# A change to a kernel

A Trainium2 kernel in raw Bass. Each change is traced through the code before it is run; then its result is given, and at the end why.

## The inputs

From the reference program:

~~~python
kernel_name = 'mk_xattn_ffn_d1_seqx_r2_a49de9'
~~~

The reference program's inputs, by name, type and shape:

~~~text
x: float32 [2, 2048, 512]
ctx_768: float32 [2, 77, 384]
L0_xattn_Wq: float32 [512, 512]
L0_xattn_Wk: float32 [384, 512]
L0_xattn_Wv: float32 [384, 512]
L0_xattn_Wo: float32 [512, 512]
L0_xattn_bo: float32 [512]
L0_ffn_gate_w: float32 [8, 512]
L0_ffn_w1: float32 [8, 512, 2048]
L0_ffn_w2: float32 [8, 2048, 512]
~~~

## The kernel

This version passes the check below. Parts that the changes do not touch are left out, as marked.

~~~python
import concourse.bass as bass
from concourse import mybir
from concourse.alu_op_type import AluOpType as ALU
from contextlib import ExitStack
import math
F32 = mybir.dt.float32
F32R = mybir.dt.float32r
BF16 = mybir.dt.bfloat16
U32 = mybir.dt.uint32
ACT = mybir.ActivationFunctionType
AX = mybir.AxisListType
P = 128
B, S, D = 2, 2048, 512
H, HD = 8, 64
J, CK = 77, 384
E, F = 8, 2048
CAP = 2 * S // E
KD, KC, KF = D // P, CK // P, F // P
# ... lines 19 to 24 left out
WC = NCH * P
# ... lines 26 to 32 left out
ROUNDS = 15
NV = 5
GC = E // 2
SC, OC = HALF + GC, D // 2 + GC
def xattn_expert_choice(nc, x, ctx, wq, wk, wv, wo, bo, gate_w, w1, w2, out):
    xn2_rows = nc.dram_tensor("xn2_rows", (B * S, D), F32, kind="Internal").ap()
    x_blk = x.rearrange("b (n t p) d -> (b n) p t d", t=TPB, p=P)
# ... lines 40 to 43 left out
    with top:
# ... lines 45 to 62 left out
        ident = fixed("ident", [P, P])
# ... lines 64 to 89 left out
        XB = put("XB", 135168, [P, 2, TPB, D])
        XN = put("XN", 151552, [P, TPB, D])
        xTh = put("xTh", 155648, [P, TPB, D], F32R)
        xTl = put("xTl", 159744, [P, TPB, D], F32R)
        st1 = fixed("st1", [P, TPB, 6])
        mv1 = fixed("mv1", [P, TPB, 2])
        rs1 = fixed("rs1", [P, TPB])
        ve1 = fixed("ve1", [P, TPB])
        nb1 = fixed("nb1", [P, TPB])
# ... lines 99 to 115 left out
        ps = top.enter_context(nc.psum_tensor("ps", [P, 8, 512], F32))
# ... lines 117 to 141 left out
        gw_sb = put("gw_sb", 166912, [E, D])
        wq_sb = w1_raw[:, 1]
        wk_sb, wv_sb = w2_raw[:, 0, 0:KC], w2_raw[:, 1, 0:KC]
        wo_sb = put("wo_sb", 0, [P, KD, 2 * OC])
        wol = put("wol", 0, [P, KD, 2 * OC], F32R)
        woh = nc.alloc_sbuf_tensor_at("woh", [P, KD, 2 * OC], F32R, offset=w_at)
        vxc = nc.alloc_sbuf_tensor_at("vxc", [P, KD, B, J], F32, offset=w_at + 8320)
# ... lines 149 to 151 left out
        ctxT = put("ctxT", 172032, [P, KC, B, J])
        wqT = put("wqT", 143360, [P, KD, D])
        kx = put("kx", 128640, [P, B, KD, PAIR])
        vxh = put("vxh", 108160, [P, B, KD, WC], F32R)
# ... lines 156 to 160 left out
        c_vx = sem("c_vx")
# ... lines 162 to 165 left out
        e_kv = sem("e_kv")
        p_wqT = sem("p_wqT")
        e_wqT = [sem(f"e_wqT{i}") for i in range(2)]
        p_fold = sem("p_fold")
        e_vxh, e_vxl, e_woh, e_wol, e_boh, e_bol = (sem(f"e_{n}") for n in "vxh vxl woh wol boh bol".split())
        e_hi = sem("e_hi")
        e_lo = sem("e_lo")
        WQ_BANKS = (0, 1, 4, 5)
# ... lines 174 to 180 stand in the diff
                src = ps[:, fold_bank(n):fold_bank(n) + 2, 0:HALF]
                hi, lo = (t[:, b, c, :].rearrange("p (h j) -> p h j", h=2)[:, :, 0:HALF] for t in (AH, AL))
# ... lines 183 to 186 left out
        d_x = [sem(f"d_x{i}") for i in range(2)]
# ... lines 188 to 190 left out
        (v_st1, v_mv1, g_ve1, g_rs1, g_nb1, a_xn, p_xT, a_xTh, v_xTl, p_s, v_nmax, a_exp, v_rec, g_prob,
         p_tails, p_pT, a_tails, v_tails, a_pTh, v_pTl, p_o, v_x1, v_lg, g_nm2, a_sq2, g_var2, g_ve2, g_rs2, g_nb2, a_xn2, g_ring,
         g_sd, v_gmax, v_gsub, a_gexp, v_grec, v_gate) = (sem(n) for n in (
             "v_st1 v_mv1 g_ve1 g_rs1 g_nb1 a_xn p_xT a_xTh v_xTl p_s v_nmax a_exp v_rec g_prob "
             "p_tails p_pT a_tails v_tails a_pTh v_pTl p_o v_x1 v_lg g_nm2 a_sq2 g_var2 g_ve2 g_rs2 g_nb2 a_xn2 g_ring "
             "g_sd v_gmax v_gsub a_gexp v_grec v_gate").split())
        g_bo, e_gsum, e_gmean, e_gcen, e_gbo, e_gdiag, p_gwT, e_gwT, e_gw, e_gwl, p_woT, e_woT, p_wog = (
            sem(n) for n in ("g_bo e_gsum e_gmean e_gcen e_gbo e_gdiag p_gwT e_gwT e_gw e_gwl p_woT e_woT "
# ... lines 199 to 201 left out
        def gate_w_cols():
            return gwT[:].rearrange("p k (h e) -> p k h e", h=2)
# ... lines 204 to 212 stand in the diff
                             ).then_inc(d_wo, 16)
            sp.wait_ge(g_bo, 1)
# ... lines 215 to 217 left out
            sp.dma_start(XB[:, 1], x_blk[1]).then_inc(d_x[1], 16)
        def pool_setup(pool):
            pool.memset(ident[:], 0.0).then_inc(c_zero, 1)
            pool.wait_ge(c_zero, 1)
            pool.affine_select(out=ident[:], in_=ident[:], compare_op=ALU.not_equal, fill=1.0, base=0,
# ... lines 223 to 234 left out
            pool.memset(head0[:, 0:J].bitcast(F32), 1.0).then_inc(c_const, 1)
            pool.memset(head0[:, J:P].bitcast(F32), 0.0).then_inc(c_const, 1)
# ... lines 237 to 243 left out
            pool.iota(part_iota[:], pattern=[[0, 1]], base=0, channel_multiplier=1,
                      allow_small_or_imprecise_dtypes=True).then_inc(c_const, 1)
# ... lines 246 to 300 stand in the diff
                        pe.wait_ge(d_wo, 32)
                    else:
                        pe.wait_ge(e_woT, 2)
                    for c in (n - 1, n):
                        for k in range(KD):
                            d0 = k * P + k // 2 * GC
                            last = nc.tensor.transpose(ps[:, 6 + c % 2, k * P:(k + 1) * P],
                                                       wo_sb[:, c, d0:d0 + P], ident[:])
                    last.then_inc(p_woT, 1)
            for last in terms:
                pass
            last.then_inc(p_wog, 1)
        def pe_fold(pe, n, terms=None):
            kind, b, c = folds[n]
            if n not in (0, 1, 2, NA, NA + 1, NA + 2):
                pe.wait_ge(e_lo, n - 2)
            if kind == "A":
                for t in range(KD):
                    last = nc.tensor.matmul(ps[:, fold_bank(n) + t // 2, (t % 2) * PAIR:(t % 2 + 1) * PAIR],
                                            wqT[:, t, c * P:(c + 1) * P], kx[:, b, t, :], start=True, stop=True)
                    if terms:
                        next(terms)
            else:
                lo, hi = c * P, (c + 1) * P
                ts = [t for t in range(KD) if t * PAIR < hi and (t + 1) * PAIR > lo]
                for h in range(2):
                    dst, cols = ps[:, fold_bank(n) + h, 0:OC], slice(h * OC, (h + 1) * OC)
                    if c == 0:
                        nc.tensor.matmul(dst, head0[:], bo_h[:, cols], start=True, stop=False)
                        nc.tensor.matmul(dst, head0[:], bo_l[:, cols], start=False, stop=False)
                    for t in ts:
                        xh, xl = (v[:, b, t, lo:hi] for v in (vxh, vxl))
                        wh, wl = (w[:, t, cols] for w in (woh, wol))
                        nc.tensor.matmul(dst, xh, wh, start=(c > 0 and t == ts[0]), stop=False)
                        nc.tensor.matmul(dst, xh, wl, start=False, stop=False)
                        last = nc.tensor.matmul(dst, xl, wh, start=False, stop=(t == ts[-1]))
            last.then_inc(p_fold, 1)
        def act_fold(act, n):
            act.wait_ge(p_fold, n + 1)
            src, hi, _ = fold_bufs(n)
            nc.scalar.activation(hi, src, ACT.Copy).then_inc(e_hi, 1)
        def dve_fold(dve, n):
            dve.wait_ge(e_hi, n + 1)
            src, hi, lo = fold_bufs(n)
            nc.vector.tensor_tensor(lo, src, hi.bitcast(F32), ALU.subtract).then_inc(e_lo, 1)
        def vx_block(t_vx, n):
            t, h = divmod(n, 2)
            col = t * PAIR + h * J
            return t_vx[h * HD:(h + 1) * HD, :, t, col:col + J], vxc[h * HD:(h + 1) * HD, t, :, :]
        def main_cols(t_wo, c):
            return t_wo[:, c].rearrange("p (h d) -> p h d", h=2)[:, :, 0:D // 2]
        def wo_gate_cols(t_wo):
            return t_wo[:].rearrange("p c (h d) -> p c h d", h=2)[:, :, :, D // 2:OC]
        def wo_gate_sums():
            return ps[:, 6, 0:KD * E].rearrange("p (c h e) -> p c h e", c=KD, h=2)
        def act_setup(act):
            act.dma_start(gw_sb[:], gate_w).then_inc(d_gw, 16)
            act.dma_start(bo_b, bo.unsqueeze(0).broadcast_to([E, D])).then_inc(d_gw, 16)
# ... lines 359 to 367 stand in the diff
                if n == 0:
                    act.wait_ge(e_gwT, 1)
                    for b in range(B):
                        nc.scalar.activation(gate_cols(AH, b), gate_w_cols(), ACT.Copy).then_inc(e_gw, 1)
                    act.wait_ge(e_kv, 2)
                    act.wait_ge(c_vx, 1)
                to, src = vx_block(vxh, n)
                nc.scalar.activation(to, src, ACT.Copy).then_inc(e_vxh, 1)
# ... lines 376 to 381 stand in the diff
            for c in range(KD):
                nc.scalar.activation(main_cols(woh, c), main_cols(wo_sb, c), ACT.Copy).then_inc(e_woh, 1)
            act.wait_ge(p_wog, 1)
            nc.scalar.activation(wo_gate_cols(woh), wo_gate_sums(), ACT.Copy).then_inc(e_woh, 1)
# ... lines 386 to 389 left out
        def dve_setup(dve):
            nc.vector.memset(kx[:], 0.0)
            dve.wait_ge(p_ctxT, 1)
            nc.vector.tensor_copy(ctxT[:].rearrange("p c b j -> p (c b j)"),
                                  ps[:, 0, 0:KC * B * J]).then_inc(e_ctxT, 1)
            dve.wait_ge(d_gw, 32)
            nc.vector.tensor_reduce(gw_sum[:], gw_sb[:], AX.X, ALU.add).then_inc(e_gsum, 1)
            dve.wait_ge(e_gsum, 1)
# ... lines 398 to 407 stand in the diff
            nc.vector.tensor_reduce(bo_gate[:], bo_b, AX.X, ALU.add).then_inc(e_gbo, 1)
            dve.wait_ge(e_gbo, 2)
            dve.wait_ge(g_bo, 1)
            nc.vector.tensor_scalar(bo_m[0:E, :].rearrange("e (h d) -> e h d", h=2)[:, :, D // 2:OC],
                                    ident[0:E, 0:E].rearrange("e (h f) -> e h f", h=2), bo_gate[:], None,
# ... lines 413 to 416 left out
            for t in range(KD):
                for h in range(2):
                    src = ps[h * HD:(h + 1) * HD, 2 + t // 2,
                             (t % 2) * B * J:(t % 2 + 1) * B * J].rearrange("p (b j) -> p b j", b=B)
                    last = nc.vector.tensor_scalar(kx[h * HD:(h + 1) * HD, :, t, h * J:(h + 1) * J], src,
                                                   -HD ** -0.5, None, ALU.mult)
            last.then_inc(e_kv, 1)
# ... lines 424 to 433 stand in the diff
                dve_fold(dve, n)
                if n in (1, 3):
                    dve.wait_ge(p_woT, n // 2 + 1)
                    nc.vector.tensor_copy(woT[:, n, :], ps[:, 7, :]).then_inc(e_woT, 1)
                if n == 1:
                    dve.wait_ge(e_gw, B)
                    for b in range(B):
# ... lines 441 to 449 stand in the diff
                        nc.vector.tensor_tensor(to, src, hi.bitcast(F32), ALU.subtract).then_inc(e_vxl, 1)
        PR = put("PR", 163840, [P, TPB, H, J])
# ... lines 452 to 455 left out
        rows_in = [t[:].rearrange("p b t d -> p (b t) d") for t in (XB, XR)]
# ... lines 457 to 478 left out
        def tile_scores(t):
            return ps[:, 2 * t:2 * t + 2, 0:HALF].rearrange("p s (h j) -> p s h j", j=J)
# ... lines 481 to 489 left out
            return ps[:, 4 + 2 * t:6 + 2 * t, 0:D // 2]
# ... lines 491 to 497 stand in the diff
             "s_vals h_hot h_used h_found h_fsum h_idx").split())
        SLOTS = 4
        GATED = NBLK // B + 1
        CHOICE = GATED + (ROUNDS + 1) // SLOTS
        def at(i, n):
            return isinstance(i, int) and i == n
        def probs_at(i):
            return (last_pTh, last_pTl) if at(i, NBLK) else (block_pTh, block_pTl)
        def round_at(i, slot):
            if not isinstance(i, int):
                return None
            k = (i - GATED) * SLOTS + slot - 2
            return k if 0 <= k < ROUNDS else None
        def choice(bank):
            inside, sums = ps[:, bank, 128:128 + E * NT], ps[:, bank, 256:256 + E * NT]
            return inside, sums, ps[:, bank, 384:384 + E * CAND], ps[:, bank, 416:416 + NV * CT]
        BANK = (3, 7)
# ... lines 515 to 539 left out
        def dve_round(dve, b, k):
            n = b * ROUNDS + k + 1
            if k == 0:
                dve.wait_ge(v_gate, (b + 1) * (NBLK // B))
                if b == 0:
                    nc.vector.memset(chain[:], 1.0)
                    link(nc.vector.memset(hit[:, 0, 0, 0:1], 0.0))
                    nc.vector.memset(chain[:, :, 0:1], 0.0)
                for m in range(CAND):
                    nc.vector.memset(bits[:, :, m:m + 1], 2.0 ** (32 * m - 95))
                nc.vector.memset(threshold(b, 0), 0.0).then_inc(s_init, 1)
                dve.wait_ge(s_init, b + 1)
            else:
                dve_narrow(dve, b, k - 1)
                dve.wait_ge(s_thr, n - 1)
                dve.wait_ge(s_bits, n - 1)
            nc.vector.tensor_tensor(u32(cand), each_cand(threshold(b, k).bitcast(U32)), u32(bits), ALU.bitwise_or).then_inc(s_cand, 1)
            dve.wait_ge(s_cand, n)
            shape = [P, E, CAND, NT]
            nc.vector.tensor_tensor(hit[:], probs[:, b].unsqueeze(2).broadcast_to(shape),
                                    cand[:].unsqueeze(3).broadcast_to(shape), ALU.is_ge).then_inc(s_hit, 1)
            nc.vector.tensor_scalar(u32(bits), u32(bits), 2, None, ALU.logical_shift_right).then_inc(s_bits, 1)
            dve.wait_ge(s_hit, n)
            with nc.allow_low_precision(reason="counts up to 16 are exact in bfloat16"):
                nc.vector.tensor_reduce(cnt[:], hit[:].rearrange("p e m t -> p (e m) t"), AX.X,
                                        ALU.add).then_inc(s_cnt, 1)
        def pe_round(pe, b, k):
            pe.wait_ge(s_cnt, b * ROUNDS + k + 1)
            nc.tensor.matmul(choice(round_bank(b, k))[2], ones_bf[:], cnt[:], start=True, stop=True).then_inc(s_tot, 1)
        def dve_masks(dve, b):
            dve_narrow(dve, b, ROUNDS - 1)
            dve.wait_ge(s_thr, (b + 1) * ROUNDS)
# ... lines 572 to 575 left out
        def pe_before(pe, b, m):
            pe.wait_ge(s_mask, 2 * b + m + 1)
            inside, sums, counts, _ = choice(BANK[b])
# ... lines 579 to 583 left out
        def dve_places(dve, b, m):
            dve.wait_ge(s_before, 2 * b + m + 1)
            inside, sums, _, _ = choice(BANK[b])
# ... lines 587 to 617 left out
        def dve_vals(b, e0, e1):
            n0, n1 = e0 * NT, e1 * NT
            shape = [P, n1 - n0, CT]
            def each(t):
                return t.unsqueeze(2).broadcast_to(shape)
            quarters = inq[:].rearrange("p c t q -> p (c t) q")[:, n0:n1, :]
            link(nc.vector.tensor_tensor(quarters, each(quarter[:].rearrange("p c t -> p (c t)")[:, n0:n1]),
                                         quarter_iota[:].unsqueeze(1).broadcast_to(shape), ALU.is_equal))
            numbers = [part_iota[:].broadcast_to([P, n1 - n0]), tile_iota[:, b].rearrange("p e t -> p (e t)")[:, n0:n1],
                       *(g[:].rearrange("p c t -> p (c t)")[:, n0:n1] for g in gp)]
            for v, number in enumerate(numbers):
                last = nc.vector.tensor_tensor(vals[:, b, e0:e1, :, v, :].rearrange("p c t q -> p (c t) q"),
                                               quarters, each(number), ALU.mult)
            last.then_inc(s_vals, 1)
# ... lines 632 to 648 left out
        def dve_found(dve, m, bank):
            c = LOOKUPS[m]
            dve.wait_ge(h_used, m + 1)
            nc.vector.tensor_copy(found[:].rearrange("p v q -> p (v q)"), choice(bank)[3]).then_inc(h_found, 1)
# ... lines 653 to 678 left out
        def sp_attention(sp):
            def step(i, u, has):
                if has(i + 4):
                    n, src = i + 4, x_blk[i + 4]
                    sp.wait_ge(a_xn, sp.snap(n - 1))
                    sp.dma_start(XB[:, u], src).then_inc(d_x[u], 16)
# ... lines 685 to 696 left out
            for i in range(-2, 4):
                if i == -1:
                    sp.wait_ge(p_fold, len(folds))
# ... lines 700 to 709 left out
        def pool_rstd1(pool, n, u):
            pool.wait_ge(v_mv1, n + 1)
            if not isinstance(n, int) or n > 0:
                pool.wait_ge(a_xn, n)
            pool.tensor_tensor(nb1[:], mv1[:, :, 0], minus_c[:], ALU.mult)
            pool.tensor_tensor(ve1[:], mv1[:, :, 1], eps_c[:], ALU.add).then_inc(g_ve1, 1)
            pool.wait_ge(g_ve1, n + 1)
            pool.tensor_tensor(rs1[:], ve1[:], pow_c[:], ALU.pow).then_inc(g_rs1, 1)
            pool.wait_ge(g_rs1, n + 1)
            pool.tensor_tensor(nb1[:], nb1[:], rs1[:], ALU.mult).then_inc(g_nb1, 1)
            pool.tensor_tensor(ring[u][:, 0, :], ve1[:], rs1[:], ALU.mult).then_inc(g_sd, 1)
# ... lines 721 to 743 left out
        def pool_gather(pool, i, qs=range(CT)):
# ... lines 745 to 747 left out
            if i == 0 and 0 in qs:
                pool.wait_ge(a_xn, NBLK)
# ... lines 750 to 788 left out
        def act_normalise(act, src, rs, nb, dst, ready, done, n, tiles=range(TPB)):
            act.wait_ge(ready, n + 1)
            for t in tiles:
                last = nc.scalar.activation(dst[:, t, :], src[:, t, :], ACT.Identity, bias=nb[:, t:t + 1],
                                            scale=rs[:, t:t + 1])
            if TPB - 1 in tiles:
                last.then_inc(done, 1)
# ... lines 796 to 801 left out
        def act_xTh(act, n):
            act.wait_ge(p_xT, n + 1)
            nc.scalar.activation(xTh[:], x_banks(n), ACT.Copy).then_inc(a_xTh, 1)
        def act_attention(act):
            def exp(i, t, u):
# ... lines 807 to 817 left out
                last.then_inc(a_exp, 1)
            def step(i, u, half, has):
                if has(i - 1):
                    pTh, _ = probs_at(i)
# ... lines 822 to 858 left out
        def stats(src, st, done):
            for t in range(TPB):
                last = nc.vector.bn_stats(st[:, t, :], src[:, t, :])
            last.then_inc(done, 1)
        def aggregate(st, mv, done):
            for t in range(TPB):
                last = nc.vector.bn_aggr(mv[:, t, :], st[:, t, :])
            last.then_inc(done, 1)
        def dve_gate_scores(dve, n):
# ... lines 868 to 870 left out
            nc.vector.tensor_tensor(gsub[:], glog[:], gmax[:].unsqueeze(2).broadcast_to([P, TPB, E]),
                                    ALU.subtract).then_inc(v_gsub, 1)
# ... lines 873 to 898 left out
        def dve_xTl(dve, n):
            dve.wait_ge(a_xTh, n + 1)
            nc.vector.tensor_tensor(xTl[:], x_banks(n), xTh[:].bitcast(F32), ALU.subtract).then_inc(v_xTl, 1)
        def dve_wo_low(dve, c):
            dve.wait_ge(e_woh, c + 1)
            nc.vector.tensor_tensor(main_cols(wol, c), main_cols(wo_sb, c), main_cols(woh, c).bitcast(F32),
                                    ALU.subtract).then_inc(e_wol, 1)
        def dve_attention(dve):
            def reciprocal(i, t):
                dve.wait_ge(a_exp, 2 * i + t + 1)
# ... lines 909 to 914 left out
            def step(i, u, half, has):
# ... lines 916 to 918 left out
                if has(i - 1):
                    dve.wait_ge(a_tails, i)
                    nc.vector.tensor_tensor(pTl[0:TAIL, :, NCH - 1, :], tails,
                                            pTh[0:TAIL, :, NCH - 1, :].bitcast(F32),
                                            ALU.subtract).then_inc(v_tails, 1)
                if round_at(i, 0) is not None:
                    dve_round(dve, 0, round_at(i, 0))
                if at(i, CHOICE + 1):
                    dve_places(dve, 0, 1)
                if has(i - 1):
                    for m, tiles in enumerate(transposed_parts(i)):
                        dve.wait_ge(a_pTh, i + m)
                        nc.vector.tensor_tensor(pTl[:, tiles, 0:NCH - 1, :], transposed_at(tiles),
                                                pTh[:, tiles, 0:NCH - 1, :].bitcast(F32),
                                                ALU.subtract).then_inc(v_pTl, 1)
# ... lines 934 to 941 left out
                if has(i + 2):
                    dve.wait_ge(d_x[u], 16 * half + 32)
                    if has(i + 1):
                        dve.wait_ge(g_sd, i + 2)
                    nc.vector.bn_stats(st1[:, 0, :], XB[:, u, 0, :])
                if has(i) and not at(i, 0):
                    maximum(i, 0)
# ... lines 949 to 957 stand in the diff
                    dve_round(dve, 0, round_at(i, 1))
                if at(i, CHOICE):
# ... lines 960 to 962 left out
                if at(i, CHOICE + 1):
                    dve_vals(0, 0, 1)
                if has(i):
                    maximum(i, 1)
                if has(i + 2):
                    nc.vector.bn_stats(st1[:, 1, :], XB[:, u, 1, :]).then_inc(v_st1, 1)
                    dve.wait_ge(v_st1, i + 3)
                if has(i):
                    reciprocal(i, 0)
# ... lines 972 to 977 stand in the diff
                    dve_one_hot(0)
                if has(i - 2) and not at(i, NBLK):
                    dve_gate(dve, i - 2)
                if round_at(i, 2) is not None:
                    dve_round(dve, 0, round_at(i, 2))
# ... lines 983 to 986 left out
                if has(i - 1):
                    dve_x1(dve, i - 1, 0, 1 - u, 16 * half + 16 * u,
                           16 * half - 16 + 16 * u if not isinstance(i, int) or i >= 3 else None)
                if at(i, 0):
                    for n in range(NA, NA + 4):
                        dve_fold(dve, n)
                if transposed(i, has):
                    dve_xTl(dve, i + 1)
                if round_at(i, 3) is not None:
                    dve_round(dve, 0, round_at(i, 3))
                if at(i, CHOICE + 1):
                    dve_found(dve, 0, BANK[0])
                if at(i, CHOICE + 2):
                    dve_vals(0, 1, E // 2)
                if at(i, 0):
                    for n in range(NA + 4, len(folds)):
# ... lines 1003 to 1012 left out
        def pe_xT(n):
            for t in range(TPB):
                for dk in range(KD):
                    last = nc.tensor.transpose(x_banks(n)[:, t, dk * P:(dk + 1) * P],
                                               XN[:, t, dk * P:(dk + 1) * P], ident[:])
            last.then_inc(p_xT, 1)
# ... lines 1019 to 1023 left out
        def pe_attention(pe):
# ... lines 1025 to 1064 left out
            def probs_T(i, has):
# ... lines 1066 to 1069 left out
                for t in range(TPB):
                    c0, n = CH[-1]
                    last = nc.tensor.transpose(tails[:, t, :], flat[:, t * HJ + c0:t * HJ + c0 + n], ident[:])
                last.then_inc(p_tails, 1)
                for t in range(TPB):
                    for c, (c0, n) in enumerate(CH[:-1]):
                        last = nc.tensor.transpose(ps[:, 4 + t, c0:c0 + P],
                                                   flat[:, t * HJ + c0:t * HJ + c0 + n], ident[:])
                last.then_inc(p_pT, 1)
            def step(i, u, half, has):
                if has(i):
                    pe.wait_ge(v_xTl, i + 1)
                if at(i, 1):
                    scores(i, 0, 0)
                    pe.wait_ge(e_lo, len(folds) - 1)
                if has(i - 1) and not at(i, NBLK):
                    probs_T(i, has)
                if round_at(i - 1, 3) is not None:
                    pe_round(pe, 0, round_at(i - 1, 3))
                if at(i, CHOICE + 1):
# ... lines 1090 to 1092 left out
                if has(i):
                    for t in range(TPB):
                        if at(i, 0):
                            pe.wait_ge(e_lo, NA - 1)
                        for part in range(2):
                            if has(i - 1) and (t, part) == (0, 1):
                                pe.wait_ge(v_tails, i)
                            if round_at(i, 0) is not None and (t, part) == (1, 0):
                                pe.wait_ge(v_lg, 2 * i - 2)
                                pe_round(pe, 0, round_at(i, 0))
# ... lines 1103 to 1108 left out
                if round_at(i, 1) is not None:
                    pe_round(pe, 0, round_at(i, 1))
                if has(i - 1):
                    if at(i, 1):
                        pe.wait_ge(e_lo, len(folds))
                    pe.wait_ge(v_pTl, i)
                    def second_tile():
                        if at(i, NBLK):
                            pe.wait_ge(v_pTl, i + 1)
# ... lines 1118 to 1124 stand in the diff
                    pe.wait_ge(e_wol, KD + 1)
# ... lines 1126 to 1133 stand in the diff
                        pe.wait_ge(v_lg, 2 * i - 2)
                    def between():
                        if round_at(i, 2) is not None:
                            pe.wait_ge(a_exp, 2 * i + 2)
                            pe_round(pe, 0, round_at(i, 2))
                        if at(i, CHOICE):
                            pe.wait_ge(a_exp, 2 * i + 2)
                            pe_before(pe, 0, 0)
                        if at(i, CHOICE + 1):
                            pe.wait_ge(a_exp, 2 * i + 2)
# ... lines 1144 to 1151 left out
        NPL = len(PLAIN) * KF
# ... lines 1153 to 1192 left out
        CHAIN = {A11: ALPHA, SS2: ALPHA, SS1: ALPHA, SS4: ALPHA, A12: BETA, SS3: GAMMA, A22: GAMMA}
# ... lines 1194 to 1201 left out
        D_BANKS = (2, 3, 0)
# ... lines 1203 to 1209 left out
        (s_prod, s_u1, s_c11, s_u2, s_u7, s_c22, s_c21, s_gelu, s_hid, s_sum, s_Wh, s_Wl, s_v2h, s_v2l, s_dn, s_ev, s_tr, s_Ta,
         s_T2, s_Td, s_Th, s_Tl, s_rows, s_scat) = (sem(f"s_{n}") for n in (
             "prod u1 c11 u2 u7 c22 c21 gelu hid sum Wh Wl v2h v2l dn ev tr Ta T2 Td Th Tl rows scat").split())
        def w_block(n, idx):
            k = {A11: 0, A12: 2, A22: 2, -1: 0}[idx]
# ... lines 1215 to 1224 stand in the diff
        HOTS = [q for q in range(VALS_AT + 1, 3 * KF + 4)
                if q % KF == KF - 1 or (q % KF > 1 and q % 2 == int(q < 2 * KF))]
# ... lines 1227 to 1230 left out
        def turn(n):
            i, f = divmod(n, KF)
            turns = TURNS_1 if i == 1 else TURNS
            return turns.index(f) if i + 1 < len(PLAIN) and f in turns else None
# ... lines 1235 to 1249 left out
        def pool_experts(pool):
# ... lines 1251 to 1263 left out
            def gather_pair(x, b):
                c = b * E + NPE + x
                pool.wait_ge(h_idx, LOOKUPS.index(c) + 1)
# ... lines 1267 to 1285 left out
            def t_low(x, j):
                for m, idx in enumerate(T_SUMS):
                    pool.wait_ge(s_Th, 4 * (2 * x + j) + m + 1)
                    pool.tensor_tensor(Tl[:, idx, j], Tf[:, idx, j], Th[:, idx, j].bitcast(F32),
                                       ALU.subtract).then_inc(s_Tl, 1)
# ... lines 1291 to 1324 left out
        def dve_weights(dve, n):
            gg, j = divmod(n, GF)
            dve.wait_ge(f_w1h, n + 1)
            nc.vector.tensor_tensor(w1_at(n)[1], w1_raw[:, gg % 2, :, j * P:(j + 1) * P],
                                    w1_at(n)[0].bitcast(F32), ALU.subtract).then_inc(f_w1l, 1)
            dve.wait_ge(f_w2h, n + 1)
            nc.vector.tensor_tensor(w2_at(n)[1], w2_raw[:, gg % 2, j, :], w2_at(n)[0].bitcast(F32),
                                    ALU.subtract).then_inc(f_w2l, 1)
        def act_token_chunk(act, i, k, bank):
            act.wait_ge(f_tr, i * KD + k + 1)
            nc.scalar.activation(eTh[i % 2][:, k, :], ps[:, bank, :], ACT.Copy).then_inc(f_eTh, 1)
        def dve_token_chunk(dve, i, k, bank):
            dve.wait_ge(f_eTh, i * KD + k + 1)
            nc.vector.tensor_tensor(eTl[i % 2][:, k, :], ps[:, bank, :], eTh[i % 2][:, k, :].bitcast(F32),
                                    ALU.subtract).then_inc(f_eTl, 1)
# ... lines 1340 to 1348 left out
        def act_experts(act):
# ... lines 1350 to 1471 left out
            for n in range(NPL):
                slot(n)
                if n % KF == KF - 1:
                    i = n // KF
# ... lines 1476 to 1486 left out
        def dve_experts(dve):
# ... lines 1488 to 1493 stand in the diff
                nc.vector.tensor_copy(hh[:, n % S3], hf[:, n % 2, :]).then_inc(f_hh, 1)
                dve.wait_ge(f_hh, n + 1)
                nc.vector.tensor_tensor(hl[:, n % S3], hf[:, n % 2, :], hh[:, n % S3].bitcast(F32),
                                        ALU.subtract).then_inc(f_h, 1)
                k = turn(n - 1)
                if k is not None:
                    dve_token_chunk(dve, (n - 1) // KF + 1, k, 6)
                if n - 1 in T_AT:
                    t_stage(0, T_AT.index(n - 1), (6, 7))
                if n in found_of:
                    dve_found(dve, found_of[n], BANK[1])
# ... lines 1505 to 1515 stand in the diff
                    dve_chosen(dve, 1)
                if n == CHOICE_AT + 2:
                    dve_places(dve, 1, 1)
                    dve_rows(dve, 1)
                if n == CHOICE_AT + 3:
                    dve_gate_parts(1)
                if n == VALS_AT:
                    dve_vals(1, 0, E)
# ... lines 1524 to 1532 left out
            def t_stage(x, s, banks):
# ... lines 1534 to 1536 left out
                if s % 2 == 0:
                    nc.vector.tensor_tensor(Tl[:, B11, j], x0, Th[:, B11, j].bitcast(F32), ALU.subtract)
                    nc.vector.tensor_tensor(Tf[:, TT1, j], Tf[:, TT3, j], x0, ALU.subtract).then_inc(s_Td, 1)
                else:
                    dve.wait_ge(s_Td, 4 * x + s)
                    nc.vector.tensor_tensor(Tf[:, TT2, j], x1, Tf[:, TT1, j], ALU.subtract).then_inc(s_T2, 1)
# ... lines 1543 to 1546 left out
                    nc.vector.tensor_tensor(Tf[:, TT4, j], x0, Tf[:, TT2, j], ALU.subtract).then_inc(s_Td, 1)
# ... lines 1548 to 1563 left out
            def w_low(n, idx):
                dve.wait_ge(s_Wh, NPR * n + W_ORDER.index(idx) + 1)
# ... lines 1566 to 1570 left out
                nc.vector.tensor_tensor(Wl[:, idx], src, Wh[:, idx].bitcast(F32), ALU.subtract).then_inc(s_Wl, 1)
            def w2_low(n, fs):
                for f in fs:
                    dve.wait_ge(s_v2h, GF * n + f + 1)
                    nc.vector.tensor_tensor(v2l[:, f], w2_raw[:, n % 2, f, :], v2h[:, f].bitcast(F32),
                                            ALU.subtract).then_inc(s_v2l, 1)
# ... lines 1577 to 1589 left out
            def low(n, m):
                b, f = HIDDEN[m]
                dve.wait_ge(s_gelu, ND * n + m + 1)
                nc.vector.tensor_tensor(hlS[:, b, f], hfS[:, b, f], hhS[:, b, f].bitcast(F32),
                                        ALU.subtract).then_inc(s_hid, 1)
# ... lines 1595 to 1669 left out
        def pe_experts(pe):
# ... lines 1671 to 1686 left out
            def down(n):
                f = n % KF
                pe.wait_ge(f_h, n + 1)
                pe.wait_ge(f_w2l, n + 1)
                for c in range(CT):
# ... lines 1692 to 1695 left out
                    last = nc.tensor.matmul(ps[:, c, :], tl, wh, start=False, stop=(f == KF - 1))
                    if f == KF - 1 and c < CT - 1:
                        last.then_inc(f_out, 1)
# ... lines 1699 to 1706 stand in the diff
                    pe.wait_ge(h_found, 2)
                    pe_before(pe, 1, 0)
                if n == CHOICE_AT + 2:
# ... lines 1710 to 1715 stand in the diff
                    t_stage(0, T_AT.index(n), (6, 7))
                if n % KF == KF - 1:
                    down(n - 1)
                    down(n)
            def t_stage(x, s, banks):
# ... lines 1721 to 1733 left out
                for b in range(B):
                    for c in range(CT):
                        last = nc.tensor.transpose(ps[:, banks[b], c * P:(c + 1) * P],
                                                   rows_in[b][:, c, k * P:(k + 1) * P], ident[:])
                last.then_inc(s_tr, 1)
            def product(n, m):
                idx, q = PRODUCTS[m]
                x, g = divmod(n, G)
                bank = CHAIN[idx][q]
                if q == 0:
                    pe.wait_ge(s_Wl, NPR * n + W_ORDER.index(idx) + 1)
                if g == 0 and q == 0:
# ... lines 1746 to 1749 left out
                    elif idx in T_SUMS:
                        pe.wait_ge(s_Tl, 8 * x + 5 + T_SUMS.index(idx))
# ... lines 1752 to 1779 left out
            def down_chunk(n, j, t):
                b, c = divmod(j, CT)
                f = F_ORDER[b][t]
                bank = D_BANKS[j % 3]
# ... lines 1784 to 1790 left out
                if c == 0:
                    pe.wait_ge(s_hid, ND * n + HIDDEN.index((b, f)) + 1)
# ... lines 1793 to 1819 left out
        with nc.Block() as block:
            @block.sync
            def _(sp):
# ... lines 1823 to 1826 left out
            def _(pool):
# ... lines 1828 to 1831 left out
            def _(act):
# ... lines 1833 to 1836 left out
            def _(dve):
# ... lines 1838 to 1841 left out
            def _(pe):
# ... lines 1843 to 1862 left out
~~~

## The check

Each version is built for the chip and then run in the instruction-level simulator with its race detector on. The run must end, and the outputs must be finite and agree with the reference within bounds. A version can fail by a data race, a semaphore race, a deadlock, NaN or inf, wrong values, a read of memory that it has not written, or a refusal by the build. The simulator fills memory that was never written with NaN and refuses most reads of bytes that still belong to an earlier tile. The race detector takes semaphore waits and drains, with what follows from them, as order. Queue order serves between TensorE's matmuls and transposes, except in the row-tile case below; on another engine it does not order a compute instruction's write after an earlier compute instruction's read, whatever the distance. It also counts as data races, when nothing orders them, two engines on one PSUM bank and 32-partition quadrant, reads included; two matmuls from different row tiles of one tiling mode into one bank and quadrant; and two Pool instructions in which different Q7 cores both read or both write the same 16 partitions, the cores being counted from each operand's start partition. A wait on an engine's compute instruction covers its earlier compute instructions. Most reads of SBUF or PSUM bytes last written under another tensor's name are refused, padding included.

## Change 1, to the kernel above

~~~diff
--- before.py
+++ after.py
@@ -174,7 +174,7 @@
         NA = B * KD
         folds = [(kind, b, c) for kind, n in (("A", KD), ("B", NCH)) for b in range(B) for c in range(n)]
         def fold_bank(n):
-            return (0, 4, 2)[n % 3] if n < NA else (6, 4, 2)[(n - NA) % 3]
+            return (0, 4, 2)[n % 3] if n < NA else (4, 0, 2)[(n - NA) % 3]
         def fold_bufs(n):
             kind, b, c = folds[n]
             if kind == "A":
@@ -204,9 +204,9 @@
         def sp_setup(sp):
             sp.dma_start(ctx_sb[:], ctx.rearrange("b j c -> j b c")).then_inc(d_ctx, 16)
             sp.dma_start(wk_sb, wk.rearrange("(c p) n -> p c n", p=P)).then_inc(d_wk, 16)
-            sp.dma_start(XB[:, 0], x_blk[0]).then_inc(d_x[0], 16)
             sp.dma_start(wq_sb, wq.rearrange("(c p) n -> p c n", p=P)).then_inc(d_wq, 16)
             sp.dma_start(wv_sb, wv.rearrange("(c p) n -> p c n", p=P)).then_inc(d_wv, 16)
+            sp.dma_start(XB[:, 0], x_blk[0]).then_inc(d_x[0], 16)
             for h in range(2):
                 sp.dma_start(wo_sb[:, :, h * OC:h * OC + D // 2],
                              wo[:, h * (D // 2):(h + 1) * (D // 2)].rearrange("(c p) n -> p c n", p=P)
@@ -246,55 +246,62 @@
             pool.iota(tile_iota[:], pattern=[[NT, B], [0, E], [1, NT]], base=0, channel_multiplier=0,
                       allow_small_or_imprecise_dtypes=True).then_inc(c_const, 1)
             pool.wait_ge(c_const, CONSTS)
+            pool.memset(vxh[:].bitcast(F32), 0.0).then_inc(c_vx, 1)
             pool_rstd1(pool, 0, 0)
-            pool.memset(vxh[:].bitcast(F32), 0.0).then_inc(c_vx, 1)
             pool.wait_ge(p_kv, 2)
             pool.memset(vxl[:].bitcast(F32), 0.0).then_inc(c_vx, 1)
+        WARM = (12, 6)
+        def pe_warm(count):
+            for _ in range(count):
+                nc.tensor.transpose(ps[:, 7, 0:P], ident[:], ident[:])
         def pe_setup(pe):
             pe.wait_ge(c_ident, 1)
+            pe_warm(WARM[0])
             pe.wait_ge(d_ctx, 16)
             for b in range(B):
                 for c in range(KC):
                     last = nc.tensor.transpose(ps[:, 0, (c * B + b) * J:(c * B + b + 1) * J],
                                         ctx_sb[:, b, c * P:(c + 1) * P], ident[0:J, 0:J])
             last.then_inc(p_ctxT, 1)
-            def keys_or_values(w):
+            pe_warm(WARM[1])
+            def keys_or_values(w, bank):
                 for t in range(KD):
                     for c in range(KC):
-                        last = nc.tensor.matmul(ps[:, 2 + t // 2, (t % 2) * B * J:(t % 2 + 1) * B * J],
+                        last = nc.tensor.matmul(ps[:, bank + t // 2, (t % 2) * B * J:(t % 2 + 1) * B * J],
                                                 w[:, c, t * P:(t + 1) * P],
                                                 ctxT[:, c, :, :].rearrange("p b j -> p (b j)"),
                                                 start=(c == 0), stop=(c == KC - 1))
                 last.then_inc(p_kv, 1)
             pe.wait_ge(e_ctxT, 1)
             pe.wait_ge(d_wk, 16)
-            keys_or_values(wk_sb)
+            keys_or_values(wk_sb, 2)
             pe.wait_ge(d_wq, 16)
             for t in range(KD):
                 for dk in range(KD):
                     last = nc.tensor.transpose(ps[:, WQ_BANKS[t], dk * P:(dk + 1) * P],
                                                wq_sb[:, dk, t * P:(t + 1) * P], ident[:])
                 last.then_inc(p_wqT, 1)
-            pe.wait_ge(a_xn, 1)
-            pe_xT(0)
             pe.wait_ge(d_wv, 16)
-            pe.wait_ge(e_kv, 1)
-            keys_or_values(wv_sb)
-            pe.wait_ge(e_gcen, 1)
-            pe.wait_ge(v_xTl, 1)
-            for c in range(KD):
-                last = nc.tensor.transpose(ps[:, 6, c * E:(c + 1) * E], gw_sb[:, c * P:(c + 1) * P],
-                                           ident[0:E, 0:E])
-            last.then_inc(p_gwT, 1)
+            keys_or_values(wv_sb, 6)
             for t in range(KD):
                 pe.wait_ge(e_wqT[t % 2], t // 2 + 1)
             terms = pe_gate_terms()
+            pe.wait_ge(e_kv, 1)
             for n in range(NA):
-                if n == 2:
+                if n == 6:
+                    pe.wait_ge(v_xTl, 1)
+                pe_fold(pe, n, terms if n >= 6 else None)
+                if n == 0:
+                    pe.wait_ge(e_gcen, 1)
                     pe.wait_ge(e_kv, 2)
-                if n == 6:
+                    for c in range(KD):
+                        last = nc.tensor.transpose(ps[:, 6, c * E:(c + 1) * E], gw_sb[:, c * P:(c + 1) * P],
+                                                   ident[0:E, 0:E])
+                    last.then_inc(p_gwT, 1)
+                if n == 4:
+                    pe.wait_ge(a_xn, 1)
                     pe.wait_ge(e_woT, KD)
-                pe_fold(pe, n, terms if n >= 6 else None)
+                    pe_xT(0)
                 if n in (1, 3):
                     if n == 1:
                         pe.wait_ge(e_gwT, 1)
@@ -359,9 +366,7 @@
             def wqT_even(t):
                 act.wait_ge(p_wqT, t + 1)
                 nc.scalar.activation(wqT[:, t, :], ps[:, WQ_BANKS[t], :], ACT.Copy).then_inc(e_wqT[0], 1)
-            act_normalise(act, XB[:, 0], rs1, nb1, XN, g_nb1, a_xn, 0)
             wqT_even(0)
-            act_xTh(act, 0)
             wqT_even(2)
             for n in range(NA):
                 act_fold(act, n)
@@ -376,6 +381,10 @@
                 if n in (1, 3):
                     act.wait_ge(p_woT, n // 2 + 1)
                     nc.scalar.activation(woT[:, n - 1, :], ps[:, 6, :], ACT.Copy).then_inc(e_woT, 1)
+                if n == 1:
+                    act_normalise(act, XB[:, 0], rs1, nb1, XN, g_nb1, a_xn, 0)
+                if n == 4:
+                    act_xTh(act, 0)
             act.wait_ge(d_wo, 32)
             act.wait_ge(e_gbo, 2)
             act.wait_ge(p_wqT, KD)
@@ -398,10 +407,6 @@
             nc.vector.tensor_scalar(gw_mean[:], gw_sum[:], 1.0 / D, None, ALU.mult).then_inc(e_gmean, 1)
             dve.wait_ge(e_gmean, 1)
             nc.vector.tensor_scalar(gw_sb[:], gw_sb[:], gw_mean[:], None, ALU.subtract).then_inc(e_gcen, 1)
-            dve.wait_ge(d_x[0], 16)
-            stats(XB[:, 0], st1, v_st1)
-            dve.wait_ge(v_st1, 1)
-            aggregate(st1, mv1, v_mv1)
             dve.wait_ge(e_gcen, 1)
             nc.vector.tensor_tensor(bo_b, bo_b, gw_sb[:], ALU.mult).then_inc(e_gbo, 1)
             dve.wait_ge(e_gbo, 1)
@@ -424,10 +429,13 @@
             for t in range(1, KD, 2):
                 dve.wait_ge(p_wqT, t + 1)
                 nc.vector.tensor_copy(wqT[:, t, :], ps[:, WQ_BANKS[t], :]).then_inc(e_wqT[1], 1)
-            dve_xTl(dve, 0)
+            dve.wait_ge(d_x[0], 16)
+            stats(XB[:, 0], st1, v_st1)
+            dve.wait_ge(v_st1, 1)
+            aggregate(st1, mv1, v_mv1)
             dve.wait_ge(p_kv, 2)
             nc.vector.tensor_copy(vxc[:].rearrange("p (s t) b j -> p s (t b j)", s=2),
-                                  ps[:, 2:4, 0:2 * B * J]).then_inc(e_kv, 1)
+                                  ps[:, 6:8, 0:2 * B * J]).then_inc(e_kv, 1)
             dve.wait_ge(p_gwT, 1)
             nc.vector.tensor_copy(gwT[:].rearrange("p c e -> p (c e)"), ps[:, 6, 0:KD * E]).then_inc(e_gwT, 1)
             for n in range(NA):
@@ -441,9 +449,11 @@
                         nc.vector.tensor_tensor(gate_cols(AL, b), gate_w_cols(), gate_cols(AH, b).bitcast(F32),
                                                 ALU.subtract).then_inc(e_gwl, 1)
                 if n == 4:
+                    dve_xTl(dve, 0)
+                if n == 5:
                     dve.wait_ge(c_vx, 2)
-                if n >= 4:
-                    for m in (2 * n - 8, 2 * n - 7):
+                if n >= 5:
+                    for m in range(2 * KD * (n - 5) // 3, 2 * KD * (n - 4) // 3):
                         dve.wait_ge(e_vxh, m + 1)
                         to, src = vx_block(vxl, m)
                         hi, _ = vx_block(vxh, m)
@@ -491,7 +501,7 @@
         def gate_out_at(t):
             return ps[:, 4 + 2 * t:6 + 2 * t, D // 2:OC]
         def x_banks(n):
-            return ps[:, 6:8, :] if isinstance(n, int) and n == 0 else ps[:, 0:2, :]
+            return ps[:, 6:8, :] if isinstance(n, int) and n <= 1 else ps[:, 0:2, :]
         (s_init, s_bits, s_cand, s_hit, s_cnt, s_tot, s_kept, s_thr, s_link, s_mask, s_before, s_placed,
          s_vals, h_hot, h_used, h_found, h_fsum, h_idx) = (sem(n) for n in (
              "s_init s_bits s_cand s_hit s_cnt s_tot s_kept s_thr s_link s_mask s_before s_placed "
@@ -949,9 +959,6 @@
                 if at(i, 0):
                     for c in range(KD // 2, KD):
                         dve_wo_low(dve, c)
-                    dve.wait_ge(e_woh, KD + 1)
-                    nc.vector.tensor_tensor(wo_gate_cols(wol), wo_gate_sums(), wo_gate_cols(woh).bitcast(F32),
-                                            ALU.subtract).then_inc(e_wol, 1)
                     dve.wait_ge(e_boh, 1)
                     nc.vector.tensor_tensor(bo_l[:], bo_m[:], bo_h[:].bitcast(F32), ALU.subtract).then_inc(e_bol, 1)
                 if round_at(i, 1) is not None:
@@ -972,6 +979,9 @@
                 if has(i + 2):
                     aggregate(st1, mv1, v_mv1)
                 if at(i, FIRST):
+                    dve.wait_ge(e_woh, KD + 1)
+                    nc.vector.tensor_tensor(wo_gate_cols(wol), wo_gate_sums(), wo_gate_cols(woh).bitcast(F32),
+                                            ALU.subtract).then_inc(e_wol, 1)
                     for c in range(KD // 2):
                         dve_wo_low(dve, c)
                 if at(i, CHOICE + 1):
@@ -1118,7 +1128,10 @@
                     out_tile(i, 0, second_tile)
                 if transposed(i, has):
                     pe.wait_ge(a_xn, i + 2)
-                    pe.wait_ge(a_exp, 2 * i + 1)
+                    if at(i, 0):
+                        pe.wait_ge(e_wol, 1)
+                    else:
+                        pe.wait_ge(a_exp, 2 * i + 1)
                     pe_xT(i + 1)
                 if at(i, 0):
                     pe.wait_ge(e_lo, NA)
@@ -1126,8 +1139,8 @@
                     pe.wait_ge(e_bol, 1)
                     pe.wait_ge(e_vxl, 2 * KD)
                     for n in range(NA, len(folds)):
-                        if n == NA + 2:
-                            pe.wait_ge(a_exp, 2)
+                        if n in (NA + 1, NA + 2):
+                            pe.wait_ge(a_exp, n - NA)
                         pe_fold(pe, n)
                 if has(i - 1):
                     if has(i - 2):
@@ -1215,10 +1228,15 @@
             half = {A11: 0, A12: 0, A22: 1, -1: 1}[idx]
             raw = w1_raw[:, n % 2].rearrange("p k (q two f) -> p k q two f", two=2, f=P)
             return raw[:, k:k + 2, :, half, :]
-        ROUNDS_AT = tuple(range(3, KF + 2))
-        assert len(ROUNDS_AT) == ROUNDS
-        COUNTS_AT = tuple(q + 1 for q in ROUNDS_AT)
-        CHOICE_AT = COUNTS_AT[-1]
+        SECOND_AT = (8, 12)
+        ROUNDS_AT = tuple(range(3, KF))
+        CHOICE_AT = KF + 2
+        def rounds_in(n):
+            if n not in ROUNDS_AT:
+                return None, None
+            k = n - ROUNDS_AT[0] + sum(q < n for q in SECOND_AT)
+            return (k, k + 1) if n in SECOND_AT else (None, k)
+        assert rounds_in(ROUNDS_AT[-1])[1] == ROUNDS - 1
         VALS_AT = CHOICE_AT + 4
         TURNS = tuple(range(KF // 2, KF, 2))
         TURNS_1 = tuple(range(KF // 2 + 3, KF - 1))
@@ -1488,6 +1506,8 @@
             def slot(n):
                 if n + 2 < NPL:
                     dve_weights(dve, n + 2)
+                if rounds_in(n)[0] is not None:
+                    dve_round(dve, 1, rounds_in(n)[0])
                 dve.wait_ge(f_gelu, n + 1)
                 if n >= S3:
                     dve.wait_ge(f_down, n - S3 + 1)
@@ -1505,11 +1525,13 @@
                 if n in hot_of:
                     dve_one_hot(hot_of[n])
                 if n == 2:
-                    dve_vals(0, E // 2, E)
+                    dve_vals(0, E // 2, E - 2)
+                if n == KF + 1:
+                    dve_vals(0, E - 2, E)
                 if n == 3:
                     dve_gate(dve, NBLK - 1)
-                if n in ROUNDS_AT:
-                    dve_round(dve, 1, ROUNDS_AT.index(n))
+                if rounds_in(n)[1] is not None:
+                    dve_round(dve, 1, rounds_in(n)[1])
                 if n == CHOICE_AT:
                     dve_masks(dve, 1)
                 if n == CHOICE_AT + 1:
@@ -1699,8 +1721,8 @@
                 last.then_inc(f_down, 1)
             def slot(n):
                 up(n)
-                if n in COUNTS_AT:
-                    pe_round(pe, 1, COUNTS_AT.index(n))
+                if rounds_in(n - 1)[1] is not None:
+                    pe_round(pe, 1, rounds_in(n - 1)[1])
                 if n in found_of:
                     pe_lookup(pe, found_of[n], BANK[1])
                 if n == CHOICE_AT + 1:
@@ -1710,6 +1732,8 @@
                     pe_before(pe, 1, 1)
                 if n % KF >= 2:
                     down(n - 2)
+                if rounds_in(n)[0] is not None:
+                    pe_round(pe, 1, rounds_in(n)[0])
                 if turn(n) is not None:
                     pe_token_chunk(pe, n // KF + 1, turn(n), 6)
                 if n in T_AT:
~~~

### Trace

1. Hunks in order.
 - `fold_bank`: B folds move from pairs (6,4,2) to (4,0,2).
 - `sp_setup`: the load of `XB[:, 0]` is issued later.
 - Pool: the `vxh` memset moves before `pool_rstd1`.
 - PE setup: warm transposes go into bank 7, values into banks 6-7, gwT after fold 0, and `pe_xT(0)` after the waits at n == 4.
 - ACT: `act_normalise` moves after n == 1, `act_xTh` after n == 4.
 - DVE: block 0 statistics move later, `vxc` is copied from banks 6-7, `dve_xTl(0)` runs at n == 4, and the vxl blocks run over n = 5..7.
 - `x_banks(1)` becomes banks 6-7.
 - DVE attention: the wol gate part moves to step FIRST.
 - PE attention: `e_wol` replaces `a_exp` before `pe_xT(1)`, and the waits at NA+1 and NA+2 become `a_exp` 1 and 2.
 - Experts: rounds of batch 1 are packed by `rounds_in`, CHOICE_AT = 18, and `dve_vals(0, ...)` is split.

2. Sizes. KD = 4, B = 2, so NA = 8. `vxh` at 108160 ends where `kx` starts, 128640: 20480 = 2·4·WC·4, so WC = 640 and NCH = 5. There are 8 + 10 = 18 folds, numbers 0 to 17.

3. PE setup banks. Warm transposes and values both write bank 7 from PE, in queue order. Can values in 6-7 meet a reader? Nothing reads 6-7 before the `vxc` copy, which waits `p_kv` 2. The gwT transposes into bank 6 then wait `e_kv` 2. Keys in 2-3 are overwritten by fold 2, behind `e_kv` 1. wq in 0, 1, 4, 5 is released by the four `e_wqT` waits before fold 0. Closed.

4. Setup cycle check. PE stops after `pe_fold(4)`'s predecessors only on `a_xn` 1 and `e_woT` 4, with `pe_fold` now called at the top of the trip. `a_xn` needs ACT at n = 1, which needs `g_nb1`, Pool, `v_mv1`, and DVE statistics placed before its `p_kv` 2 wait. No link returns to `pe_xT(0)`. ACT n = 4 waits `p_xT` 1. DVE n = 4 waits `a_xTh` 1. PE n = 6 waits `v_xTl` 1. All advance. The gate terms start at n = 6 in bank 6, after that wait.

5. vxl blocks. n = 5 gives m 0..1, n = 6 gives 2..4, n = 7 gives 5..7: eight blocks. The largest wait is `e_vxh` 8, met by ACT's trip n = 7. `c_vx` 2 is waited at n = 5, before the first vxl write. PE waits `e_vxl` 2·KD = 8. The Pool memsets both remain, `vxh` first; ACT still waits `c_vx` 1. Closed.

6. Attention step 0, `pe_xT(1)` into 6-7. Bank 6 holds the wo gate sums, read by ACT (`e_woh` 5) and then DVE. DVE now performs its gate read first within FIRST, ahead of `dve_wo_low`, behind `e_woh` KD+1. If FIRST precedes step 0, `e_wol` 1 means both reads ended. FIRST's value is left out, but the other half of `dve_wo_low` at step 0 fits it. The total stays 5 = KD+1.

7. First B folds. n = 8 uses 4-5, last held by fold 7, covered by `e_lo` NA. n = 9 uses 0-1, where scores of tile 0 lie (`tile_scores(0)` is banks 0-1); `a_exp` 1 frees them. n = 10 uses 2-3, freed by `a_exp` 2. Later folds wait `e_lo` n−2, the previous user of the pair. Closed.

8. Last B folds. (n−8)%3 gives: fold 15 → 1 → banks 0-1; fold 16 → banks 2-3; fold 17 → 0 → banks 4-5. PE's last fold wait is `pe_fold(17)`: `e_lo` 15, which covers fold 14 only. Before the change no B fold used 0-1, and fold 17 used 6-7.

9. PE step 1 opens with `pe.wait_ge(v_xTl, i + 1)`, value 2, then `scores(i, 0, 0)`, and only afterwards `pe.wait_ge(e_lo, len(folds) - 1)`, value 17. Scores of tile 0 write bank 0 or the pair 0-1. Does anything order fold 15's readers before that? `dve_fold(15)` reads `ps[:, 0:2, 0:HALF]` and posts `e_lo` 16. In DVE step 0 the order is folds 8..11, then `dve_xTl(dve, i + 1)`, then folds from NA+4 = 12. So `v_xTl` 2 is posted before fold 15 is read. `a_exp` up to 2 cannot help either: folds 9 and 10 wait on it. The body of `scores` is left out; an exp-type wait there could reach only block 0's exps. Matmul writes on bank 0 are thus unordered with the DVE (and ACT) read of fold 15.

10. Second place. After `e_lo` 17, `probs_T(1)` transposes into `ps[:, 4 + t, ...]`, banks 4 and 5. Fold 17 lies there now, and its low read posts `e_lo` 18. The wait `pe.wait_ge(e_lo, len(folds))` stands later, before the output tiles. The old bank 6 for fold 17 matched that layout. Lines 1066-1069 may hold a probability wait, so this place is weaker than step 9. The Trainium skill's PSUM page treats a TensorE write against a VectorE or ScalarE read on one bank and quadrant as a collision, even at disjoint columns.

11. `x_banks(1)` release. Output tile 1 uses 6-7 in step 1, after `v_xTl` 2. Fine. Tails appear to share bank 1 (released by `v_tails` before part 1 of the scores), and they follow `e_lo` 17, so fold 15 is clear for them.

12. Expert rounds. n = 3..15 is 13 trips plus 2 second rounds, 15 in all: n = 8 gives (5, 6), n = 9 gives 7, n = 12 gives (10, 11), n = 15 gives 14. PE serves [0] in the same slot after `down(n - 2)`, and [1] in slot n+1, ahead of the next [0]. DVE's [0] waits for `s_tot` of the round before, served at the top of that slot after `up(n)`; `up(n)` is fed by weights issued earlier. No cycle shows. The split `dve_vals` adds an `s_vals` increment; no wait on it is printed.

13. Weighing. Setup closes by its waits. The fold rotation was changed while the step 1 waits kept the old layout: scores into bank 0 need `e_lo` 16 and hold only 15, and probabilities into bank 4 need 18 and hold 17. The first is met earlier and is unordered on every schedule unless a hidden line in `scores` covers it. A PSUM data race is forecast.

Verdict before the run: it fails with a data race (chance of passing: 13 in 100).

### Result

The version failed with a data race.

~~~text
PsumBankConflict: PSUM bank conflict (core 0): Activation READ(ps) and the earlier PE WRITE(ps) both use PSUM bank 0, partitions 0-31, and nothing orders them: the earlier instruction is PE instruction #301 and engine Activation is only synchronized with PE instructions through #282.
Prior Instruction I-8822 :  PE Matmult wait:S[v_xTl]>=2 out=[dt.float32@ps_set:[[4096, 128], [1, 312]]] in=[dt.float32r@AH_122_set:[[4992, 128], [1, 312]], dt.float32r@xTh_78_set:[[1024, 128], [1, 128]]] start_tensor_calc=True stop_tensor_calc=False tile_size=(128, 128) tile_position=(0, 0) 
Current Instruction I-1669 : ACT Activation wait:S[p_fold]>=16 out=[dt.float32r@BH_124_set+3640:[[5200, 128], [1, 520]]] in=[dt.float32@ps_set:[[4096, 128], [512, 2], [1, 260]], 0, 1, 0] func=ActivationFunctionType.Copy  update:S[e_hi]++1
~~~

## Trying a fix

Step 9 found it: PE #301 is `scores(1, 0, 0)` in bank 0 behind `v_xTl` 2, and the Activation read behind `p_fold` 16 is fold 15's. The scores need `e_lo` 16. Step 10's twin, fold 17 in banks 4-5 under `probs_T`, needs 18.

~~~diff
--- before.py
+++ after.py
@@ -1091,6 +1091,7 @@
                     pe.wait_ge(v_xTl, i + 1)
                 if at(i, 1):
+                    pe.wait_ge(e_lo, len(folds) - 2)
                     scores(i, 0, 0)
-                    pe.wait_ge(e_lo, len(folds) - 1)
+                    pe.wait_ge(e_lo, len(folds))
                 if has(i - 1) and not at(i, NBLK):
                     probs_T(i, has)
~~~

`e_lo` 16 follows both reads of fold 15, since `dve_fold` waits for `e_hi`; `e_lo` 18 clears banks 2-5 before the probabilities and the second tile's scores. All ten B folds are issued in PE step 0 and DVE reads them in its step 0, so no cycle shows. The placement of ACT's last folds is left out and is likely step 0. A hidden expert fault, such as the extra `s_vals` count, remains the larger risk. Chance of passing: 77 in 100.

The patched version passed the check.

The run confirms that both waits are met without a deadlock and that no fault which the check sees is left; it does not tell whether the second place was a fault of its own. The patched version was not run on a chip. The patch cures the fault and gives up only the early start of `scores(1, 0, 0)` and of `probs_T` ahead of the last fold reads. The raise to 18 was not tested alone. The later `pe.wait_ge(e_lo, len(folds))` now adds nothing. The forecast guessed at ACT's left-out folds, and said so.

## Why change 1 failed

Two engines must be ordered per PSUM bank and 32-partition quadrant, reads included, by the check's rules and the Trainium skill's PSUM page. Before the change the fold rotation itself protected these lines: fold 15 lay in banks 4-5 and no B fold used banks 0-1. A chip could be harmed, depending on timing: an overlap raises `PSUM_COLLISION`, and a score write that comes early enough destroys fold 15 before it is read.

The trace in hindsight. The forecast was right, and step 9 decided it, with steps 7 and 8 supplying the count: 16 needed, 15 held. The message names ACT's read; step 9 followed DVE's and put ACT's in brackets, the same missing order.

Step 4 is false in "PE stops after `pe_fold(4)`'s predecessors only on `a_xn` 1 and `e_woT` 4": `pe_xT(0)` follows `pe_fold(4)` itself, and that fold first waits for `e_lo` 2. Its conclusion stands. Step 9 is also false in "`dve_fold(15)` reads `ps[:, 0:2, 0:HALF]`": that slice is the A branch of `fold_bufs`, and fold 15 is a B fold, of which `pe_fold` writes `0:OC` and the message shows 260 columns per bank read. The banks, and so the conclusion, are the same.

The result settles that no hidden line in `scores` covered the first place. Step 10's second place is likely real but was not run by itself; the patched version closes it with `e_lo` 18. The passing run also settles the check's view of the setup and round reordering. Steps 6 (FIRST), 10, 11 (tails) and 12 leaned on left-out lines.

To carry over. When a rotation of PSUM banks changes, recompute the bank of the last few users and compare each with the next phase's first writes, counting the semaphore value that both readers of that bank must have reached.
